# A change to a kernel

A Trainium2 kernel in raw Bass. Each change is traced through the code before it is run; then its result is given, and at the end why.

## The inputs

The reference program's inputs, by name, type and shape:

~~~text
x: float32 [8, 256, 512]
cond_2048: float32 [8, 512]
L0_cond_W_emb: float32 [512, 1024]
L0_cond_b_emb: float32 [1024]
L0_cond_g_norm: float32 [512]
L0_cond_W_qkv: float32 [512, 1536]
L0_cond_g_q: float32 [32]
L0_cond_g_k: float32 [32]
L0_cond_W_out: float32 [512, 512]
L0_ffn_norm_w: float32 [512]
L0_ffn_gate_w: float32 [32, 512]
L0_ffn_w13: float32 [32, 512, 512]
L0_ffn_w2: float32 [32, 256, 512]
L0_ffn_shared_gate_w: float32 [512, 256]
L0_ffn_shared_up_w: float32 [512, 256]
L0_ffn_shared_down_w: float32 [256, 512]
~~~

## The kernel

This version passes the check below. Parts that the changes do not touch are left out, as marked.

~~~python
from contextlib import ExitStack
import concourse.bass as bass
from concourse import mybir
F32 = mybir.dt.float32
I32 = mybir.dt.int32
U32 = mybir.dt.uint32
ALU = mybir.AluOpType
ACT = mybir.ActivationFunctionType
AX_X = mybir.AxisListType.X
P = 128
NB, SEQ, D = 8, 256, 512
KC = D // P
HEADS, DH = 16, 32
# ... lines 14 to 21 stand in the diff
CH = CAP // P
SH = NTOK // CAP
W1N, W2N = KC * 2 * I, IC * D
WN = W1N + W2N
# ... lines 26 to 43 stand in the diff
        return not first
    if off == 1:
        return not last
# ... lines 47 to 54 stand in the diff
    eng.wait_ge(sem, value)
def adaln_moe_kernel(nc, x, cond, W_emb, b_emb, g_norm, W_qkv, g_q, g_k, W_out, norm_w, gate_w, w13, w2,
                     w_gate, w_up, w_down, out):
    xn_d = nc.dram_tensor("xn_scratch", [NTOK, D], F32).ap()
    tab_d = nc.dram_tensor("slot_table", [E * CAP, 1], I32).ap()
    eo_d = nc.dram_tensor("expert_rows", [NTOK + E * CAP, D], F32).ap()
# ... lines 61 to 64 left out
    with ExitStack() as ctx:
        def sb(name, shape, dt=F32):
            return ctx.enter_context(nc.sbuf_tensor(name, shape, dt))
        def pb(name, shape):
            return ctx.enter_context(nc.psum_tensor(name, shape, F32))
        def sem(name):
            return ctx.enter_context(nc.semaphore(name))
        x_all = sb("x_all", [P, NT, D])
        wqkv = sb("wqkv", [P, KC, 3 * D])
        wout = sb("wout", [P, KC, D])
# ... lines 75 to 83 left out
        gqk = sb("gqk", [P, 3])
        nw = sb("nw", [P, D])
        gate_rows = sb("gate_rows", [E, D])
        gateT = sb("gateT", [P, KC, E])
        ident = sb("ident", [P, P])
# ... lines 89 to 92 left out
        zeros_f = sb("zeros_f", [P, 2, D])
        zeros_i = sb("zeros_i", [P, P], I32)
        xsq = sb("xsq", [P, D])
        ssx = sb("ssx", [P, 2])
        rsx = sb("rsx", [P, 2])
        xs = sb("xs", [P, 2, D])
        xmT = sb("xmT", [P, 2, KC, P])
        sq = sb("sq", [P, D])
        ss = sb("ss", [P, HEADS])
        rs = sb("rs", [P, HEADS])
        eps_x, eps_h, eps_kq = sb("eps_x", [P, 1]), sb("eps_h", [P, 1]), sb("eps_kq", [P, HEADS])
        minus_half = sb("minus_half", [P, HEADS])
# ... lines 105 to 118 stand in the diff
        xn = sb("xn", [P, 2, D])
        xnT = sb("xnT", [P, KC, P])
        lg = sb("lg", [P, NT, E])
        top8 = sb("top8", [P, NT, 8])
# ... lines 123 to 128 left out
        onehot = probs[:, :, :, :].rearrange("p a i n -> p (a i n)").rearrange("p (t k e) -> p t k e", t=NT, k=TOPK)
# ... lines 130 to 147 left out
        xrows = wqkv[:, :, 0:D]
        xTs = sb("xTs", [P, KC, P])
        sg = sb("sg", [P, I])
        hid = sb("hid", [P, I])
        hidT = sb("hidT", [P, IC, P])
        orow = sb("orow", [P, D])
# ... lines 154 to 160 stand in the diff
        psG1 = psS[:, 0, 0, :, :].rearrange("p a n -> p (a n)")
        psXT = psS[:, 0, 1, :, :].rearrange("p a (c n) -> p (a c) n", n=P)
        psG2 = psS[:, 1, 0, :, :].rearrange("p a n -> p (a n)")
        psHT = psS[:, 1, 1, 0, :].rearrange("p (c n) -> p c n", n=P)
        x_loaded = sem("x_loaded")
        emb_loaded, wemb_loaded, wqkv_loaded, wout_loaded = (sem(f"{n}_loaded") for n in ("emb", "wemb", "wqkv", "wout"))
        small_loaded, gate_loaded = sem("small_loaded"), sem("gate_loaded")
        zeros_set, ident_raw, consts_ready, table_cleared = sem("zeros_set"), sem("ident_raw"), sem("consts_ready"), sem("table_cleared")
        embT_ps, embT_sb, ss_ps, ss_added, mod_step, mod_ready = (sem(n) for n in ("embT_ps", "embT_sb", "ss_ps", "ss_added", "mod_step", "mod_ready"))
# ... lines 170 to 179 stand in the diff
        rows_in = [sem(f"rows_in{c}") for c in range(CH)]
        idx_copied, w_loaded = sem("idx_copied"), sem("w_loaded")
        xt_done, xTs_ready, g1_done, sg_ready, hid_ready, ht_done, hidT_ready, g2_done, orow_ready, orow_stored, orow_free = (
            sem(n) for n in ("xt_done", "xTs_ready", "g1_done", "sg_ready", "hid_ready", "ht_done", "hidT_ready", "g2_done", "orow_ready", "orow_stored", "orow_free"))
        slot_copied, acc_step, acc_done = sem("slot_copied"), sem("acc_step"), sem("acc_done")
        rows_c_in = [sem(f"rows_c_in{a}") for a in range(2)]
        rows_s_in = [sem(f"rows_s_in{a}") for a in range(2)]
        out_stored = sem("out_stored")
        eo_zeroed, pool_passed, xn_free = sem("eo_zeroed"), sem("pool_passed"), sem("xn_free")
        x_eps, h_eps, kq_eps = sem("x_eps"), sem("h_eps"), sem("kq_eps")
        ws_loaded, eo_complete, gqk_ready, scat_copied, slots_ready, cnt_step, w_step = (
            sem(n) for n in ("ws_loaded", "eo_complete", "gqk_ready", "scat_copied", "slots_ready", "cnt_step", "w_step"))
        block = ctx.enter_context(nc.Block())
        def batches(eng, body):
            body(0, True, False, False)
            with eng.Fori(1, NB - 2) as b:
# ... lines 196 to 205 left out
        def steps_of(eng, j, e):
            if e is None:
                return j * CH - 1, j * CH, CH
            before = eng.value_load(meta[0:1, e, 0:1], min_val=SH * CH - 1, max_val=(SH + E) * CH)
            return before, before + 1, eng.value_load(meta[0:1, e, 1:2], min_val=2, max_val=CH)
        def n_kq(b):
            return 4 * b
        @block.sync
        def _(sp):
            sp.dma_start(x_all[:, 0:TPB, :], x_t[0:TPB].rearrange("t p d -> p t d")).then_inc(x_loaded, 16)
# ... lines 216 to 218 left out
            sp.dma_start(wout[:, :, :], W_out.rearrange("(k p) n -> p k n", p=P)).then_inc(wout_loaded, 16)
            for b in range(1, NB):
                sp.wait_ge(x_loaded, 16 * b)
                sp.dma_start(x_all[:, TPB * b:TPB * (b + 1), :],
                             x_t[TPB * b:TPB * (b + 1)].rearrange("t p d -> p t d")).then_inc(x_loaded, 16)
# ... lines 224 to 254 left out
            def body(j, e, fetch):
                before, s, n = steps_of(sp, j, e)
# ... lines 257 to 287 left out
            def finish(i, more):
                for a in range(2):
                    sp.wait_ge(acc_done, 2 * i + a + 1)
                    sp.dma_start(out_t[2 * i + a], x_all[:, 2 * i + a, :]).then_inc(out_stored, 16)
# ... lines 292 to 298 left out
        def _(pool):
            def pool_wait(sem, value):
                wait(pool, sem, value)
                if not isinstance(value, int):
                    pool.sem_inc(pool_passed, 1)
            pool.memset(zeros_i[:, :], 0).then_inc(zeros_set, 1)
            pool.memset(zeros_f[:, :, :], 0.0).then_inc(zeros_set, 1)
            pool.memset(ident[:, :], 0.0).then_inc(ident_raw, 1)
# ... lines 307 to 311 left out
            pool_wait(ident_raw, 5)
            pool.affine_select(out=ident[:, :], in_=ident[:, :], compare_op=ALU.not_equal, fill=1.0, base=0,
                               pattern=[[-1, P]], channel_multiplier=1).then_inc(consts_ready, 1)
            pool.affine_select(out=tri[:, :], in_=ones[:, :], compare_op=ALU.is_ge, fill=0.0, base=-1,
                               pattern=[[1, P]], channel_multiplier=-1).then_inc(consts_ready, 1)
            pool.dma_start(bemb[:, :], b_emb.rearrange("(k p) -> p k", p=P),
# ... lines 318 to 324 stand in the diff
            pool.dma_start(gate_rows[:, :], gate_w).then_inc(gate_loaded, 16)
            pool_wait(zeros_set, 2)
            pool.dma_start(tab_d.rearrange("(p n) a -> p (n a)", p=P), zeros_i[:, :]).then_inc(table_cleared, 16)
            def rsqrt(out, squares, width, plus_eps, eps_added, done, n):
                pool_wait(done, n)
                pool.tensor_scalar(plus_eps[:, :], squares, width * EPS, None, ALU.add).then_inc(eps_added, 1)
                pool_wait(eps_added, n + 1)
                pool.tensor_tensor(out, plus_eps[:, :], minus_half[:, 0:plus_eps.shape[1]], ALU.pow).then_inc(done, 1)
            def input_rs(b, t):
                tile = TPB * b + t
                pool_wait(xsq_done, tile + 1)
                pool_wait(xs_ready, tile - 1)
                rsqrt(rsx[:, t:t + 1], ssx[:, t:t + 1], D, eps_x, x_eps, rsx_done, tile)
            def product_rs(kind, b, t):
# ... lines 339 to 345 stand in the diff
                    pool_wait(kq_ss, n + 1)
                    pool_wait(kq_hat, n)
                    rsqrt(rs[:, :], ss[:, :], DH, eps_kq, kq_eps, kq_rs, n)
# ... lines 349 to 366 stand in the diff
                        pool_wait(xt_done, (j - 1) * CH + c + 1)
                    pool.dma_start(xrows[:, c, :], xn_t[j * CH + c]).then_inc(rows_in[c], 16)
            pool_wait(xn_stored, 16 * NT)
            shared_rows(0)
            shared_rows(1)
            pool_wait(scat_ready, 1)
            pool_wait(table_cleared, 16)
            GROUP = 4
            with pool.Fori(0, NT // GROUP) as i:
                pool.tensor_copy(scat_cur[:, :, :], scat_i[:, bass.ds(i * GROUP, GROUP), :]).then_inc(scat_copied, 1)
                pool.tensor_copy(tok_cur[:, :], tok_id[:, bass.ds(i * GROUP, GROUP)]).then_inc(scat_copied, 1)
                pool_wait(scat_copied, 2 * i + 2)
# ... lines 379 to 384 left out
                pool_wait(scattered, 16 * GROUP * TOPK * (i + 1))
# ... lines 386 to 388 left out
            def gather(e):
                pool_wait(rows_in[CH - 1], 16 * (SH + e))
                pool.tensor_copy(idx_cur[:, :], idx_all[:, bass.ds(e * CH, CH)]).then_inc(idx_copied, 1)
                pool_wait(idx_copied, e + 1)
# ... lines 393 to 396 left out
                before = pool.value_load(meta[0:1, e, 0:1], min_val=SH * CH - 1, max_val=(SH + E) * CH)
                for c in range(CH):
                    pool_wait(xt_done, (prev + c + 2) if c < 2 else before + 1)
# ... lines 400 to 402 left out
            pool_wait(idx_ready, 1)
            pool_wait(meta_ready, 1)
# ... lines 405 to 407 left out
            pool_wait(eo_complete, 1)
            def gather_slots(i, a, tile):
                if i is not None:
                    pool_wait(acc_done, 2 * i + a + 1)
                pool.tensor_copy(slot_cur[:, a, :], slot_i[:, tile, :]).then_inc(slot_copied, 1)
                pool_wait(slot_copied, tile + 1)
# ... lines 414 to 423 left out
        def _(pe):
            def transposes(dst, src, k=KC, rows=P, width=P):
                for i in range(k):
                    last = pe.transpose(dst[:, i, 0:rows], src[:, i * width:(i + 1) * width], ident[0:rows, 0:rows])
                return last
            pe.wait_ge(consts_ready, 2)
            pe.wait_ge(emb_loaded, 16)
            transposes(psP[:, 0, :, :], emb[:, :], rows=NB).then_inc(embT_ps, 1)
            pe.wait_ge(gate_loaded, 16)
            transposes(psP[:, 1, :, :], gate_rows[:, :], rows=E).then_inc(gateT_ps, 1)
            pe.wait_ge(embT_sb, 1)
            pe.wait_ge(wemb_loaded, 16)
            for j in range(2 * KC):
                for k in range(KC):
                    mm = pe.matmul(psF[:, j * NB:(j + 1) * NB], wemb[:, k, j * P:(j + 1) * P], embT[:, k, :],
# ... lines 439 to 475 stand in the diff
                    for k in range(KC):
                        mm = pe.matmul(psP[:, bank, 0, 0:E], xnT[:, k, :], gateT[:, k, :], start=(k == 0), stop=(k == KC - 1))
                    mm.then_inc(rt_ps, 1)
            def product(lhsT, rhs):
                for k in range(KC):
                    mm = pe.matmul(psF[:, :], lhsT[:, k, :], rhs[:, k, :], start=(k == 0), stop=(k == KC - 1))
                return mm
            def big(task, b, psF_free):
                kind, off, t = task
                tile = TPB * (b + off) + t
# ... lines 486 to 493 stand in the diff
                    product(xmT[:, t, :, :], wqkv[:, :, j * D:(j + 1) * D]).then_inc(v_ps if kind == "v" else kq_ps, 1)
            def psF_copied(b, u, first, last):
                while True:
                    u -= 1
# ... lines 498 to 541 stand in the diff
                        big(BIG[u], b, psF_copied(b, u, first, last))
                scores(b, 0)
                for u in range(UNITS):
                    n = UNITS * b + u
                    if u + 1 < UNITS:
# ... lines 547 to 550 left out
                    else:
                        transposed_probs(u)
                        product_of(u)
# ... lines 554 to 577 stand in the diff
                for c in range(KC):
                    mm = pe.matmul(psG1, xTs[:, c, :], w[:, c * 2 * I:(c + 1) * 2 * I], start=(c == 0), stop=(c == KC - 1))
                mm.then_inc(g1_done, 1)
# ... lines 581 to 583 left out
            def step_down(k, w):
# ... lines 585 to 588 left out
                for c in range(IC):
                    mm = pe.matmul(psG2, hidT[:, c, :], w[:, W1N + c * D:W1N + (c + 1) * D], start=(c == 0), stop=(c == IC - 1))
                mm.then_inc(g2_done, 1)
# ... lines 592 to 594 left out
            def expert(j, e, last):
                before, s, n = steps_of(pe, j, e)
# ... lines 597 to 640 left out
            pe.matmul(psO[:, :], ones[:, :], mask[:, :, :].rearrange("p t e -> p (t e)"), start=True, stop=True).then_inc(pos_ps, 1)
# ... lines 642 to 645 left out
            pe.transpose(psP[:, 0, 0, :], tab_f[:, :], ident[:, :]).then_inc(tabT_ps, 1)
# ... lines 647 to 652 left out
        def _(act):
            def input_square(b, t):
                tile = TPB * b + t
                wait(act, x_loaded, 16 * (b + 1))
                wait(act, rsx_done, tile - 1)
                wait(act, xsq_done, tile)
                act.activation(xsq[:, :], x_all[:, tile, :], ACT.Square, accum_out=ssx[:, t:t + 1]).then_inc(xsq_done, 1)
            def product_read(kind, b, t):
# ... lines 661 to 691 stand in the diff
            act.activation(embT[:, :, :], psP[:, 0, :, 0:NB], ACT.Copy).then_inc(embT_sb, 1)
            act.wait_ge(gateT_ps, 1)
# ... lines 694 to 718 stand in the diff
                        product_read(kind, b + off, t)
                exps(0)
                for u in range(UNITS):
                    if u == 0:
                        exps(u + 1)
                        product_task(u)
                        probs_read(u)
                    else:
                        probs_read(u)
                        if u + 1 < UNITS:
                            exps(u + 1)
                        product_task(u)
                    for kind, off, t, bank in SMALL[u]:
                        if exists(b, off, first, last, before_last):
                            small_read(kind, b + off, t, bank)
# ... lines 734 to 742 stand in the diff
                act.wait_ge(xt_done, k + 1)
                act.activation(xTs[:, :, :], psXT, ACT.Copy).then_inc(xTs_ready, 1)
            def step(k, more=True):
# ... lines 746 to 749 left out
            def expert(j, e, last):
                before, s, n = steps_of(act, j, e)
                step(s)
                if e is None:
                    for c in range(1, CH):
                        step(s + c, not (last and c == CH - 1))
# ... lines 756 to 776 left out
        def _(dve):
            def input_scale(b, t):
                tile = TPB * b + t
                wait(dve, rsx_done, tile + 1)
                wait(dve, xT_ps, tile - 1)
# ... lines 782 to 806 stand in the diff
                    wait(dve, xT_ps, tile + 1)
                    for k in range(KC):
# ... lines 809 to 823 stand in the diff
            dve.tensor_scalar(gnorm[:, :], gnorm[:, :], float(D) ** 0.5, None, ALU.mult).then_inc(mod_step, 1)
            dve.wait_ge(ss_added, 1)
            dve.wait_ge(mod_step, 1)
            dve.scalar_tensor_tensor(out=scale_m[:, :, :], in0=ss_emb[:, 0:KC, :].rearrange("p k b -> p b k"), scalar=1.0,
                                     in1=gnorm[:, :].unsqueeze(1).to_broadcast([P, NB, KC]),
                                     op0=ALU.add, op1=ALU.mult).then_inc(mod_ready, 1)
            dve.tensor_copy(shift_m[:, :, :], ss_emb[:, KC:2 * KC, :].rearrange("p k b -> p b k")).then_inc(mod_ready, 1)
            dve.tensor_scalar(nw[:, :], nw[:, :], float(D) ** 0.5, None, ALU.mult).then_inc(nw_ready, 1)
            dve.scalar_tensor_tensor(out=gqk[:, 2:3], in0=gqk[:, 0:1], scalar=float(DH) ** 0.5, in1=gqk[:, 1:2],
                                     op0=ALU.mult, op1=ALU.mult).then_inc(gqk_ready, 1)
            dve.wait_ge(mod_ready, 2)
            dve.wait_ge(nw_ready, 1)
# ... lines 836 to 899 stand in the diff
            def out_rows(k):
                if isinstance(k, int) and k < 0:
                    return
# ... lines 903 to 910 left out
            dve.wait_ge(lg_ready, NT)
# ... lines 912 to 928 left out
            dve.reduce_sum(mask[:, :, :], onehot[:, :, :, :].rearrange("p t k e -> p t e k"), AX_X).then_inc(mask_ready, 1)
# ... lines 930 to 933 left out
            for t in range(NT):
                dve.wait_ge(rt_step, 4 + t)
                dve.tensor_tensor(carry[:, t + 1, :], carry[:, t, :], psO[:, t * E:(t + 1) * E], ALU.add).then_inc(rt_step, 1)
            done = 4 + NT
            dve.wait_ge(rt_step, done)
            dve.tensor_tensor(pos[:, :, :], psF[:, :].rearrange("p (t e) -> p t e", e=E), carry[:, 0:NT, :], ALU.add).then_inc(rt_step, 1)
            dve.wait_ge(rt_step, done + 1)
            dve.tensor_tensor(onehot[:, :, :, :], onehot[:, :, :, :], pos[:, :, :].unsqueeze(2).to_broadcast([P, NT, TOPK, E]),
                              ALU.mult).then_inc(rt_step, 1)
# ... lines 943 to 982 left out
            def expert(j, e, last):
                before, s, n = steps_of(dve, j, e)
# ... lines 985 to 1011 left out
            with dve.Fori(0, NT // 2) as i:
                for a in range(2):
# ... lines 1014 to 1017 left out
                    for k in range(TOPK):
                        dve.wait_ge(acc_step, TOPK * tile + k + 1)
                        add = dve.scalar_tensor_tensor(out=x_all[:, tile, :], in0=rows_c[:, a, k, :], scalar=w_all[:, tile, k:k + 1],
# ... lines 1021 to 1039 left out
~~~

## The check

Each version is built for the chip and then run in the instruction-level simulator with its race detector on. The run must end, and the outputs must be finite and agree with the reference within bounds. A version can fail by a data race, a semaphore race, a deadlock, NaN or inf, wrong values, a read of memory that it has not written, or a refusal by the build. The simulator fills memory that was never written with NaN and refuses most reads of bytes that still belong to an earlier tile.

## Change 1, to the kernel above

~~~diff
--- before.py
+++ after.py
@@ -14,8 +14,10 @@
 TPB = SEQ // P
 NT = NB * TPB
 NTOK = NB * SEQ
-HPG = P // DH
-UNITS = TPB * HEADS // HPG
+HPC = P // DH
+HPU = 2
+UNITS = HEADS // HPU
+BLK = HPU * TPB
 E, I, TOPK = 32, 256, 4
 IC = I // P
 CAP = 2 * NTOK * TOPK // E
@@ -26,18 +28,18 @@
 WBUF = 3
 EPS = 1e-6
 SKIP = 1 << 20
-BIG = [("k", 1, 0), ("op", -1, 1), ("q", 1, 0), ("v", 1, 0), ("k", 1, 1), ("op", 0, 0), ("q", 1, 1), ("v", 1, 1)]
+BIG = [("op", -1, 0), ("op", -1, 1), ("k", 1, 0), ("q", 1, 0), ("k", 1, 1), ("q", 1, 1), ("v", 1, 0), ("v", 1, 1)]
 SMALL = [
-    [("oT", -1, 1, 0)],
-    [("xT", 1, 1, 0), ("qT", 0, 1, 1)],
-    [("rt", -1, 0, 1), ("nT", -1, 1, 0)],
+    [("qk", 0, 2, 0)],
+    [("xT", 1, 1, 1)],
+    [("qk", 0, 3, 0), ("nT", -1, 0, 1)],
+    [("rt", -1, 0, 0), ("nT", -1, 1, 1)],
     [("rt", -1, 1, 0)],
-    [("oT", 0, 0, 0)],
-    [("xT", 2, 0, 0), ("qT", 1, 0, 1)],
-    [("nT", 0, 0, 0)],
-    [("kT", 1, 0, 0), ("kT", 1, 1, 1)],
+    [],
+    [("qk", 1, 0, 0)],
+    [("qk", 1, 1, 0), ("xT", 2, 0, 1)],
 ]
-XS = {0: (1, 1), 4: (2, 0)}
+XS = {0: (1, 1), 6: (2, 0)}
 KQ_ORDER = {("k", 0): 0, ("q", 0): 1, ("k", 1): 2, ("q", 1): 3}
 def exists(b, off, first, last, before_last):
     if off == -1:
@@ -47,8 +49,10 @@
     if off == 2:
         return not (last or before_last)
     return True
-def head_of(u, i):
-    return 2 * (u % KC // 2) + i // 2, 2 * (u % 2) + i % 2
+def two_before(tile, t):
+    return tile if t == 0 else tile - 1
+def head_of(u, a):
+    return u // 2, 2 * (u % 2) + a
 def wait(eng, sem, value):
     if isinstance(value, int) and value <= 0:
         return
@@ -105,14 +109,16 @@
         qk_hat = sb("qk_hat", [P, 4, D])
         qT = sb("qT", [P, 2, KC, P])
         kT = sb("kT", [P, KC, 2, P])
-        v_sb = sb("v_sb", [P, 2, 2 * D])
-        nmax = sb("nmax", [P, 2, HPG])
-        sums = sb("sums", [P, 2, HPG])
-        rsums = sb("rsums", [P, 2, HPG])
-        probs = sb("probs", [P, 2, HPG, SEQ])
-        probsT = sb("probsT", [P, HPG, 2, P])
-        o_sb = sb("o_sb", [P, 2, D])
-        oT = sb("oT", [P, KC, P])
+        kq_sb = sb("kq_sb", [P, D])
+        v_next = sb("v_next", [P, TPB, D])
+        v_sb = sb("v_sb", [P, TPB, D])
+        nmax = sb("nmax", [P, 2, BLK])
+        sums = sb("sums", [P, 2, BLK])
+        rsums = sb("rsums", [P, 2, BLK])
+        probs = sb("probs", [P, 2, BLK, SEQ])
+        probsT = sb("probsT", [P, HPU, TPB, SEQ])
+        oT = sb("oT", [P, TPB, KC, P])
+        h_sb = sb("h_sb", [P, D])
         hsq = sb("hsq", [P, D])
         ssh = sb("ssh", [P, 2])
         rsh = sb("rsh", [P, 2])
@@ -154,7 +160,7 @@
         rows_c = wbuf[:, :, :].rearrange("p a n -> p (a n)")[:, 0:2 * 4 * D].rearrange("p (a k n) -> p a k n", a=2, k=4)
         rows_s = xrows[:, 0:2, :]
         slot_cur = sb("slot_cur", [P, 2, TOPK], I32)
-        psS = pb("psS", [P, 2, 2, 2, SEQ])
+        psS = pb("psS", [P, 2, HPU, TPB, SEQ])
         psP = pb("psP", [P, 2, KC, P])
         psO = pb("psO", [P, D])
         psF = pb("psF", [P, D])
@@ -170,10 +176,10 @@
         gateT_ps, gateT_sb, wout_ready, gqk_step, nw_ready = (sem(n) for n in ("gateT_ps", "gateT_sb", "wout_ready", "gqk_step", "nw_ready"))
         xsq_done, rsx_done, xs_ready, xT_ps, xT_sb = (sem(n) for n in ("xsq_done", "rsx_done", "xs_ready", "xT_ps", "xT_sb"))
         kq_ps, kq_sq, kq_ss, kq_rs, kq_hat, v_ps, v_ready = (sem(n) for n in ("kq_ps", "kq_sq", "kq_ss", "kq_rs", "kq_hat", "v_ps", "v_ready"))
-        qT_ps, qT_ready, kT_ps, kT_ready = (sem(n) for n in ("qT_ps", "qT_ready", "kT_ps", "kT_ready"))
+        kq_copied, h_copied, v_moved, qk_ps, qk_ready = (sem(n) for n in ("kq_copied", "h_copied", "v_moved", "qk_ps", "qk_ready"))
         scores_ready, max_ready, exp_done, sums_read = (sem(n) for n in ("scores_ready", "max_ready", "exp_done", "sums_read"))
-        pT_ps, pT_sb0, pT_sb1, pv_done, o_ready = (sem(n) for n in ("pT_ps", "pT_sb0", "pT_sb1", "pv_done", "o_ready"))
-        oT_ps, oT_ready, h_ps, hsq_done, rsh_done, xn_ready, h_added = (sem(n) for n in ("oT_ps", "oT_ready", "h_ps", "hsq_done", "rsh_done", "xn_ready", "h_added"))
+        pT_ps, pT_sb0, pT_sb1, pv_done, probs_ready = (sem(n) for n in ("pT_ps", "pT_sb0", "pT_sb1", "pv_done", "probs_ready"))
+        oT_ready, h_ps, hsq_done, rsh_done, xn_ready, h_added = (sem(n) for n in ("oT_ready", "h_ps", "hsq_done", "rsh_done", "xn_ready", "h_added"))
         nT_ps, nT_ready, rt_ps, lg_ready, xn_stored = (sem(n) for n in ("nT_ps", "nT_ready", "rt_ps", "lg_ready", "xn_stored"))
         top_done, rt_step, wexp_in, wexp_done, mask_ready, pos_ps, w_ready = (sem(n) for n in ("top_done", "rt_step", "wexp_in", "wexp_done", "mask_ready", "pos_ps", "w_ready"))
         scat_ready, meta_ready, scattered, tab_loaded, tabf_ready, tabT_ps, idx_ready = (sem(n) for n in ("scat_ready", "meta_ready", "scattered", "tab_loaded", "tabf_ready", "tabT_ps", "idx_ready"))
@@ -318,7 +324,7 @@
                            allow_slow_non_contiguous=True).then_inc(small_loaded, 16)
             pool.dma_start(gnorm[:, :], g_norm.rearrange("(k p) -> p k", p=P),
                            allow_slow_non_contiguous=True).then_inc(small_loaded, 16)
-            for i in range(HPG):
+            for i in range(HPC):
                 pool.dma_start(gqk[i * DH:(i + 1) * DH, 0:1], g_q.rearrange("(p a) -> p a", a=1)).then_inc(small_loaded, 16)
                 pool.dma_start(gqk[i * DH:(i + 1) * DH, 1:2], g_k.rearrange("(p a) -> p a", a=1)).then_inc(small_loaded, 16)
             pool.dma_start(nw[:, :], norm_w.rearrange("(a d) -> a d", a=1).to_broadcast([P, D])).then_inc(small_loaded, 16)
@@ -339,7 +345,7 @@
                 tile = TPB * b + t
                 if kind == "op":
                     pool_wait(hsq_done, tile + 1)
-                    pool_wait(xn_ready, tile - 1)
+                    pool_wait(xn_ready, two_before(tile, t))
                     rsqrt(rsh[:, t:t + 1], ssh[:, t:t + 1], D, eps_h, h_eps, rsh_done, tile)
                 elif kind != "v":
                     n = n_kq(b) + KQ_ORDER[kind, t]
@@ -349,18 +355,21 @@
             input_rs(0, 0)
             input_rs(0, 1)
             input_rs(1, 0)
-            for t in range(TPB):
-                for kind in "kqv":
-                    product_rs(kind, 0, t)
+            for kind, _, t in BIG[2:]:
+                product_rs(kind, 0, t)
             def body(b, first, last, before_last):
+                pool_wait(v_ready, TPB * (b + 1))
+                pool_wait(pv_done, UNITS * b)
+                pool.tensor_copy(v_sb[:, :, :], v_next[:, :, :]).then_inc(v_moved, 1)
                 for u in range(UNITS):
+                    if u in XS and exists(b, XS[u][0], first, last, before_last):
+                        input_rs(b + XS[u][0], XS[u][1])
                     kind, off, t = BIG[u]
                     if exists(b, off, first, last, before_last):
                         product_rs(kind, b + off, t)
-                    if u in XS and exists(b, XS[u][0], first, last, before_last):
-                        input_rs(b + XS[u][0], XS[u][1])
             batches(pool, body)
-            product_rs("op", NB - 1, 1)
+            for t in range(TPB):
+                product_rs("op", NB - 1, t)
             def shared_rows(j):
                 for c in range(CH):
                     if not (isinstance(j, int) and j == 0):
@@ -439,37 +448,33 @@
                                    start=(k == 0), stop=(k == KC - 1))
             mm.then_inc(ss_ps, 1)
             def scores(b, u):
-                t, n = u // KC, UNITS * b + u
-                wait(pe, qT_ready, TPB * b + t + 1)
-                wait(pe, kT_ready, TPB * (b + 1))
+                n = UNITS * b + u
+                wait(pe, qk_ready, KC * b + u // 2 + 1)
                 wait(pe, exp_done, n - 1)
-                for i in range(HPG):
-                    g, row = head_of(u, i)
+                for a in range(HPU):
+                    g, row = head_of(u, a)
                     rows = slice(row * DH, (row + 1) * DH)
-                    mm = pe.matmul(psS[:, u % 2, i % 2, i // 2, :], qT[rows, t, g, :],
-                                   kT[rows, g, :, :].rearrange("p t n -> p (t n)"), start=True, stop=True)
+                    for t in range(TPB):
+                        mm = pe.matmul(psS[:, u % 2, a, t, :], qT[rows, t, g, :],
+                                       kT[rows, g, :, :].rearrange("p t n -> p (t n)"), start=True, stop=True)
                 mm.then_inc(scores_ready, 1)
             def small(task, b, u, in_loop=True):
                 kind, off, t, bank = task
                 tile = TPB * (b + off) + t
                 n = UNITS * b + u
-                if in_loop and bank is not None:
+                if in_loop:
                     wait(pe, pT_sb0 if bank == 0 else pT_sb1, n + 1)
                 if kind == "xT":
                     wait(pe, xs_ready, tile + 1)
                     transposes(psP[:, bank, :, :], xs[:, t, :]).then_inc(xT_ps, 1)
-                if kind == "oT":
-                    wait(pe, o_ready, KC * (tile + 1))
-                    transposes(psP[:, bank, :, :], o_sb[:, t, :]).then_inc(oT_ps, 1)
                 if kind == "nT":
                     wait(pe, xn_ready, tile + 1)
                     transposes(psP[:, bank, :, :], xn[:, t, :]).then_inc(nT_ps, 1)
-                if kind == "qT":
-                    wait(pe, kq_hat, n_kq(b + off) + KQ_ORDER["q", t] + 1)
-                    transposes(psP[:, bank, :, :], qk_hat[:, KQ_ORDER["q", t], :]).then_inc(qT_ps, 1)
-                if kind == "kT":
-                    wait(pe, kq_hat, n_kq(b + off) + KQ_ORDER["k", t] + 1)
-                    transposes(psP[:, bank, :, :], qk_hat[:, KQ_ORDER["k", t], :]).then_inc(kT_ps, 1)
+                if kind == "qk":
+                    wait(pe, kq_hat, n_kq(b + off) + 4)
+                    for i, m in enumerate((KQ_ORDER["q", 0], KQ_ORDER["q", 1], KQ_ORDER["k", 0], KQ_ORDER["k", 1])):
+                        tr = pe.transpose(psP[:, bank, i, :], qk_hat[:, m, t * P:(t + 1) * P], ident[:, :])
+                    tr.then_inc(qk_ps, 1)
                 if kind == "rt":
                     wait(pe, nT_ready, tile + 1)
                     wait(pe, lg_ready, tile)
@@ -486,8 +491,8 @@
                 for s, v in psF_free:
                     wait(pe, s, v)
                 if kind == "op":
-                    wait(pe, oT_ready, tile + 1)
-                    product(oT, wout).then_inc(h_ps, 1)
+                    wait(pe, oT_ready, KC * (b + off + 1))
+                    product(oT[:, t, :, :], wout).then_inc(h_ps, 1)
                 else:
                     wait(pe, xT_sb, tile + 1)
                     j = "qkv".index(kind)
@@ -498,44 +503,43 @@
                     if u < 0:
                         return [(v_ready, TPB * (b + 1))]
                     kind, off, t = BIG[u]
-                    if not exists(b, off, first, last, False):
-                        continue
-                    if kind == "op":
-                        return [(h_added, TPB * (b + off) + t + 1)]
-                    if kind == "v":
-                        return [(v_ready, TPB * (b + off) + t + 1)]
-                    return [(kq_hat, n_kq(b + off) + KQ_ORDER[kind, t] + 1)]
+                    if exists(b, off, first, last, False):
+                        return [copy_of(kind, b + off, t)]
+            def copy_of(kind, b, t):
+                if kind == "op":
+                    return h_copied, TPB * b + t + 1
+                if kind == "v":
+                    return v_ready, TPB * b + t + 1
+                return kq_copied, n_kq(b) + KQ_ORDER[kind, t] + 1
             pe.wait_ge(ss_added, 1)
             pe.wait_ge(gateT_sb, 1)
             for t in range(TPB):
                 small(("xT", 0, t, t), 0, 0, in_loop=False)
             pe.wait_ge(wqkv_loaded, 16)
             before = []
-            for t in range(TPB):
-                for kind in "kqv":
-                    big((kind, 0, t), 0, before)
-                    before = [(v_ready, t + 1)] if kind == "v" else [(kq_hat, KQ_ORDER[kind, t] + 1)]
-                if t == 0:
-                    pe.wait_ge(xT_sb, 2)
-                    small(("xT", 1, 0, 0), 0, 0, in_loop=False)
-                    small(("qT", 0, 0, 1), 0, 0, in_loop=False)
-            pe.wait_ge(xT_sb, 3)
-            pe.wait_ge(qT_ready, 1)
-            small(("kT", 0, 0, 0), 0, 0, in_loop=False)
-            small(("kT", 0, 1, 1), 0, 0, in_loop=False)
+            for kind, _, t in BIG[2:]:
+                big((kind, 0, t), 0, before)
+                before = [copy_of(kind, 0, t)]
+            small(("xT", 1, 0, 1), 0, 0, in_loop=False)
+            small(("qk", 0, 0, 0), 0, 0, in_loop=False)
+            pe.wait_ge(qk_ready, 1)
+            small(("qk", 0, 1, 0), 0, 0, in_loop=False)
             pe.wait_ge(wout_ready, 1)
             def body(b, first, last, before_last):
                 def transposed_probs(u):
                     n = UNITS * b + u
-                    wait(pe, exp_done, n + 1)
+                    wait(pe, probs_ready, n + 1)
                     if u:
-                        for kind, off, t, bank in SMALL[u - 1]:
-                            if bank is not None and exists(b, off, first, last, before_last):
-                                done = {"oT": oT_ready, "xT": xT_sb, "nT": nT_ready, "qT": qT_ready, "kT": kT_ready, "rt": lg_ready}[kind]
-                                wait(pe, done, TPB * (b + off) + t + 1)
-                    for i in range(HPG):
-                        for c in range(TPB):
-                            tr = pe.transpose(psP[:, i // 2, (i % 2) * 2 + c, :], probs[:, u % 2, i, c * P:(c + 1) * P], ident[:, :])
+                        held = [(k, b + off, t) for k, off, t, _ in SMALL[u - 1] if exists(b, off, first, last, before_last)]
+                    else:
+                        held = [("qk", b, 1)] + ([] if last else [("xT", b + 1, 0)])
+                    for kind, bb, t in held:
+                        done = {"xT": xT_sb, "nT": nT_ready, "qk": qk_ready, "rt": lg_ready}[kind]
+                        wait(pe, done, (KC if kind == "qk" else TPB) * bb + t + 1)
+                    for a in range(HPU):
+                        for t in range(TPB):
+                            for c in range(TPB):
+                                tr = pe.transpose(psP[:, a, c * TPB + t, :], probs[:, u % 2, a * TPB + t, c * P:(c + 1) * P], ident[:, :])
                     tr.then_inc(pT_ps, 1)
                 def product_of(u):
                     if exists(b, BIG[u][1], first, last, before_last):
@@ -554,24 +558,23 @@
                     for task in SMALL[u]:
                         if exists(b, task[1], first, last, before_last):
                             small(task, b, u)
-                    wait(pe, o_ready, n)
                     wait(pe, pT_sb0, n + 1)
                     wait(pe, pT_sb1, n + 1)
-                    wait(pe, v_ready, TPB * (b + 1))
-                    for i in range(HPG):
-                        g, row = head_of(u, i)
-                        h = g * HPG + row
-                        at = i * DH
+                    wait(pe, v_moved, b + 1)
+                    wait(pe, oT_ready, KC * b + u // 2)
+                    for a in range(HPU):
+                        g, row = head_of(u, a)
+                        h = g * HPC + row
                         for c in range(TPB):
-                            mm = pe.matmul(psO[:, at:at + DH], probsT[:, i, c, :],
-                                           v_sb[:, b % 2, c * D + h * DH:c * D + (h + 1) * DH],
-                                           start=(c == 0), stop=(c == TPB - 1))
+                            mm = pe.matmul(psO[row * DH:(row + 1) * DH, 0:SEQ], v_sb[:, c, h * DH:(h + 1) * DH],
+                                           probsT[:, a, c, :], start=(c == 0), stop=(c == TPB - 1))
                     mm.then_inc(pv_done, 1)
             batches(pe, body)
-            small(("oT", -1, 1, 0), NB, 0, in_loop=False)
-            big(("op", -1, 1), NB, [(h_added, NT - 1)])
-            small(("rt", -1, 0, 1), NB, 0, in_loop=False)
-            small(("nT", -1, 1, 0), NB, 0, in_loop=False)
+            big(("op", -1, 0), NB, [(h_copied, NT - TPB)])
+            big(("op", -1, 1), NB, [(h_copied, NT - 1)])
+            small(("nT", -1, 0, 1), NB, 0, in_loop=False)
+            small(("rt", -1, 0, 0), NB, 0, in_loop=False)
+            small(("nT", -1, 1, 1), NB, 0, in_loop=False)
             small(("rt", -1, 1, 0), NB, 0, in_loop=False)
             def step_gate_up(k, w):
                 wait(pe, xTs_ready, k + 1)
@@ -661,31 +664,33 @@
                 tile = TPB * b + t
                 if kind == "v":
                     wait(act, v_ps, tile + 1)
-                    act.activation(v_sb[:, b % 2, t * D:(t + 1) * D], psF[:, :], ACT.Copy).then_inc(v_ready, 1)
+                    wait(act, v_moved, b)
+                    act.activation(v_next[:, t, :], psF[:, :], ACT.Copy).then_inc(v_ready, 1)
                 elif kind == "op":
                     wait(act, h_ps, tile + 1)
-                    wait(act, rsh_done, tile - 1)
+                    wait(act, xn_ready, tile)
+                    act.activation(h_sb[:, :], psF[:, :], ACT.Copy).then_inc(h_copied, 1)
+                    wait(act, h_copied, tile + 1)
+                    wait(act, rsh_done, two_before(tile, t))
                     wait(act, hsq_done, tile)
-                    act.activation(hsq[:, :], psF[:, :], ACT.Square, accum_out=ssh[:, t:t + 1]).then_inc(hsq_done, 1)
+                    act.activation(hsq[:, :], h_sb[:, :], ACT.Square, accum_out=ssh[:, t:t + 1]).then_inc(hsq_done, 1)
                 else:
                     n = n_kq(b) + KQ_ORDER[kind, t]
                     wait(act, kq_ps, n + 1)
+                    wait(act, kq_hat, n)
+                    act.activation(kq_sb[:, :], psF[:, :], ACT.Copy).then_inc(kq_copied, 1)
+                    wait(act, kq_copied, n + 1)
                     wait(act, kq_ss, n)
-                    act.activation(sq[:, :], psF[:, :], ACT.Square).then_inc(kq_sq, 1)
+                    act.activation(sq[:, :], kq_sb[:, :], ACT.Square).then_inc(kq_sq, 1)
             def small_read(kind, b, t, bank):
                 tile = TPB * b + t
-                if kind == "oT":
-                    wait(act, oT_ps, tile + 1)
-                    act.activation(oT[:, :, :], psP[:, bank, :, :], ACT.Copy).then_inc(oT_ready, 1)
                 if kind == "nT":
                     wait(act, nT_ps, tile + 1)
                     act.activation(xnT[:, :, :], psP[:, bank, :, :], ACT.Copy).then_inc(nT_ready, 1)
-                if kind == "qT":
-                    wait(act, qT_ps, tile + 1)
-                    act.activation(qT[:, t, :, :], psP[:, bank, :, :], ACT.Copy, scale=gqk[:, 2:3]).then_inc(qT_ready, 1)
-                if kind == "kT" and t == 1:
-                    wait(act, kT_ps, tile + 1)
-                    act.activation(kT[:, :, t, :], psP[:, bank, :, :], ACT.Copy).then_inc(kT_ready, 1)
+                if kind == "qk":
+                    wait(act, qk_ps, KC * b + t + 1)
+                    act.activation(qT[:, :, t, :], psP[:, bank, 0:TPB, :], ACT.Copy, scale=gqk[:, 2:3])
+                    act.activation(kT[:, t, :, :], psP[:, bank, TPB:2 * TPB, :], ACT.Copy).then_inc(qk_ready, 1)
             input_square(0, 0)
             input_square(0, 1)
             act.wait_ge(embT_ps, 1)
@@ -694,25 +699,24 @@
             act.activation(gateT[:, :, :], psP[:, 1, :, 0:E], ACT.Copy).then_inc(gateT_sb, 1)
             input_square(1, 0)
             act.wait_ge(gqk_ready, 1)
-            for t in range(TPB):
-                for kind in "kqv":
-                    product_read(kind, 0, t)
-                if t == 0:
-                    small_read("qT", 0, 0, 1)
-            small_read("kT", 0, 1, 1)
+            for kind, _, t in BIG[2:]:
+                product_read(kind, 0, t)
+            small_read("qk", 0, 0, 0)
+            small_read("qk", 0, 1, 0)
             def body(b, first, last, before_last):
                 def exps(u):
                     n = UNITS * b + u
                     wait(act, max_ready, n + 1)
                     wait(act, pT_ps, n - 1)
                     wait(act, sums_read, n - 1)
-                    for i in range(HPG):
-                        ex = act.activation(probs[:, u % 2, i, :], psS[:, u % 2, i % 2, i // 2, :], ACT.Exp,
+                    for i in range(BLK):
+                        ex = act.activation(probs[:, u % 2, i, :], psS[:, u % 2, i // TPB, i % TPB, :], ACT.Exp,
                                             bias=nmax[:, u % 2, i:i + 1], accum_out=sums[:, u % 2, i:i + 1])
                     ex.then_inc(exp_done, 1)
                 def probs_read(u):
                     wait(act, pT_ps, UNITS * b + u + 1)
-                    act.activation(probsT[:, 2:4, :, :].rearrange("p i c n -> p (i c) n"), psP[:, 1, :, :], ACT.Copy).then_inc(pT_sb1, 1)
+                    act.activation(probsT[:, 1, :, :].rearrange("p c n -> p (c n)"),
+                                   psP[:, 1, :, :].rearrange("p c n -> p (c n)"), ACT.Copy).then_inc(pT_sb1, 1)
                 def product_task(u):
                     kind, off, t = BIG[u]
                     if exists(b, off, first, last, before_last):
@@ -734,9 +738,10 @@
                     if u in XS and exists(b, XS[u][0], first, last, before_last):
                         input_square(b + XS[u][0], XS[u][1])
             batches(act, body)
-            small_read("oT", NB - 1, 1, 0)
-            product_read("op", NB - 1, 1)
-            small_read("nT", NB - 1, 1, 0)
+            for t in range(TPB):
+                product_read("op", NB - 1, t)
+            for t in range(TPB):
+                small_read("nT", NB - 1, t, 1)
             act.wait_ge(wexp_in, 1)
             act.activation(wexp[:, :, :], wexp[:, :, :], ACT.Exp).then_inc(wexp_done, 1)
             def rows_turned(k):
@@ -782,25 +787,25 @@
                 dve.tensor_scalar(xs[:, t, :], x_all[:, tile, :], rsx[:, t:t + 1], None, ALU.mult).then_inc(xs_ready, 1)
             def product_read(kind, b, t):
                 tile = TPB * b + t
-                if kind == "v":
-                    return
                 if kind == "op":
+                    wait(dve, h_copied, tile + 1)
+                    dve.tensor_tensor(x_all[:, tile, :], h_sb[:, :], x_all[:, tile, :], ALU.add).then_inc(h_added, 1)
                     wait(dve, rsh_done, tile + 1)
-                    wait(dve, xn_free, tile - 1)
-                    wait(dve, nT_ps, tile - 1)
-                    dve.scalar_tensor_tensor(out=xn[:, t, :], in0=psF[:, :], scalar=rsh[:, t:t + 1], in1=nw[:, :],
+                    wait(dve, xn_free, two_before(tile, t))
+                    wait(dve, nT_ps, two_before(tile, t))
+                    dve.scalar_tensor_tensor(out=xn[:, t, :], in0=h_sb[:, :], scalar=rsh[:, t:t + 1], in1=nw[:, :],
                                              op0=ALU.mult, op1=ALU.mult).then_inc(xn_ready, 1)
-                    dve.tensor_tensor(x_all[:, tile, :], psF[:, :], x_all[:, tile, :], ALU.add).then_inc(h_added, 1)
-                    return
-                m = KQ_ORDER[kind, t]
-                n = n_kq(b) + m
-                wait(dve, kq_sq, n + 1)
-                wait(dve, kq_rs, n)
-                dve.reduce_sum(ss[:, :], sq[:, :].rearrange("p (h d) -> p h d", d=DH), AX_X).then_inc(kq_ss, 1)
-                wait(dve, kq_rs, n + 1)
-                wait(dve, qT_ps if kind == "q" else kT_ps, TPB * (b - 1) + t + 1)
-                dve.tensor_tensor(qk_hat[:, m, :].rearrange("p (h d) -> p h d", d=DH), psF[:, :].rearrange("p (h d) -> p h d", d=DH),
-                                  rs[:, :].unsqueeze(2).to_broadcast([P, HEADS, DH]), ALU.mult).then_inc(kq_hat, 1)
+                elif kind != "v":
+                    m = KQ_ORDER[kind, t]
+                    n = n_kq(b) + m
+                    wait(dve, kq_sq, n + 1)
+                    wait(dve, kq_rs, n)
+                    dve.reduce_sum(ss[:, :], sq[:, :].rearrange("p (h d) -> p h d", d=DH), AX_X).then_inc(kq_ss, 1)
+                    wait(dve, kq_rs, n + 1)
+                    wait(dve, qk_ps, KC * b)
+                    dve.tensor_tensor(qk_hat[:, m, :].rearrange("p (h d) -> p h d", d=DH),
+                                      kq_sb[:, :].rearrange("p (h d) -> p h d", d=DH),
+                                      rs[:, :].unsqueeze(2).to_broadcast([P, HEADS, DH]), ALU.mult).then_inc(kq_hat, 1)
             def small_read(kind, b, t, bank):
                 tile = TPB * b + t
                 if kind == "xT":
@@ -809,15 +814,12 @@
                         ts = dve.tensor_scalar(xmT[:, t, k, :], psP[:, bank, k, :], scale_m[:, b, k:k + 1],
                                                shift_m[:, b, k:k + 1], ALU.mult, ALU.add)
                     ts.then_inc(xT_sb, 1)
-                if kind == "kT" and t == 0:
-                    wait(dve, kT_ps, tile + 1)
-                    dve.tensor_copy(kT[:, :, t, :], psP[:, bank, :, :]).then_inc(kT_ready, 1)
                 if kind == "rt":
                     wait(dve, rt_ps, tile + 1)
                     dve.tensor_copy(lg[:, tile, :], psP[:, bank, 0, 0:E]).then_inc(lg_ready, 1)
             input_scale(0, 0)
             input_scale(0, 1)
-            dve.wait_ge(small_loaded, 16 * (3 + 2 * HPG))
+            dve.wait_ge(small_loaded, 16 * (3 + 2 * HPC))
             dve.wait_ge(ss_ps, 1)
             dve.tensor_tensor(ss_emb[:, :, :], psF[:, 0:2 * KC * NB].rearrange("p (j b) -> p j b", b=NB),
                               bemb[:, :].unsqueeze(2).to_broadcast([P, 2 * KC, NB]), ALU.add).then_inc(ss_added, 1)
@@ -836,64 +838,66 @@
             small_read("xT", 0, 0, 0)
             small_read("xT", 0, 1, 1)
             input_scale(1, 0)
-            for t in range(TPB):
-                for kind in "kqv":
-                    product_read(kind, 0, t)
-                if t == 0:
-                    small_read("xT", 1, 0, 0)
+            for kind, _, t in BIG[2:]:
+                product_read(kind, 0, t)
+            small_read("xT", 1, 0, 1)
             dve.wait_ge(wout_loaded, 16)
             dve.wait_ge(consts_ready, 2)
             for k in range(KC):
                 tt = dve.tensor_tensor(wout[:, k, k * P:(k + 1) * P], wout[:, k, k * P:(k + 1) * P], ident[:, :], ALU.add)
             tt.then_inc(wout_ready, 1)
-            small_read("kT", 0, 0, 0)
             def body(b, first, last, before_last):
                 def row_max(u):
                     n = UNITS * b + u
                     wait(dve, scores_ready, n + 1)
                     wait(dve, exp_done, n - 1)
-                    dve.tensor_reduce(nmax[:, u % 2, :].rearrange("p (g r) -> p g r", g=2),
-                                      psS[:, u % 2, :, :, :].rearrange("p r g n -> p g r n"), AX_X, ALU.max,
-                                      negate=True).then_inc(max_ready, 1)
+                    dve.tensor_reduce(nmax[:, u % 2, :].rearrange("p (a t) -> p a t", a=HPU), psS[:, u % 2, :, :, :],
+                                      AX_X, ALU.max, negate=True).then_inc(max_ready, 1)
+                def normalise(u):
+                    n = UNITS * b + u
+                    wait(dve, exp_done, n + 1)
+                    wait(dve, probs_ready, n - 1)
+                    dve.reciprocal(rsums[:, u % 2, :], sums[:, u % 2, :]).then_inc(sums_read, 1)
+                    wait(dve, sums_read, n + 1)
+                    for i in range(BLK):
+                        ts = dve.tensor_scalar(probs[:, u % 2, i, :], probs[:, u % 2, i, :], rsums[:, u % 2, i:i + 1], None, ALU.mult)
+                    ts.then_inc(probs_ready, 1)
                 def probs_read(u):
                     wait(dve, pT_ps, UNITS * b + u + 1)
-                    dve.tensor_copy(probsT[:, 0:2, :, :].rearrange("p i c n -> p (i c) n"), psP[:, 0, :, :]).then_inc(pT_sb0, 1)
+                    dve.tensor_copy(probsT[:, 0, :, :].rearrange("p c n -> p (c n)"),
+                                    psP[:, 0, :, :].rearrange("p c n -> p (c n)")).then_inc(pT_sb0, 1)
                 def product_task(u):
+                    if u < 0:
+                        return
                     kind, off, t = BIG[u]
                     if exists(b, off, first, last, before_last):
                         product_read(kind, b + off, t)
                 row_max(0)
+                normalise(0)
                 for u in range(UNITS):
                     n = UNITS * b + u
+                    if u:
+                        probs_read(u)
                     if u + 1 < UNITS:
                         row_max(u + 1)
-                    if u == 0:
-                        product_task(u)
+                    product_task(u - 1)
+                    if u + 1 < UNITS:
+                        normalise(u + 1)
+                    if not u:
                         probs_read(u)
-                    else:
-                        probs_read(u)
-                        product_task(u)
                     for kind, off, t, bank in SMALL[u]:
                         if exists(b, off, first, last, before_last):
                             small_read(kind, b + off, t, bank)
-                    t = u // KC
-                    tile = TPB * b + t
-                    wait(dve, exp_done, n + 1)
-                    dve.reciprocal(rsums[:, u % 2, :], sums[:, u % 2, :]).then_inc(sums_read, 1)
-                    wait(dve, sums_read, n + 1)
-                    wait(dve, pv_done, n + 1)
-                    wait(dve, oT_ps, tile - 1)
-                    g0, row0 = head_of(u, 0)
-                    heads = o_sb[:, t, :].rearrange("p (g r d) -> p g r d", g=KC, d=DH)[:, g0:g0 + 2, row0:row0 + 2, :]
-                    dve.tensor_tensor(heads, psO[:, 0:HPG * DH].rearrange("p (g r d) -> p g r d", g=2, d=DH),
-                                      rsums[:, u % 2, :].rearrange("p (g r) -> p g r", g=2).unsqueeze(3).to_broadcast([P, 2, 2, DH]),
-                                      ALU.mult).then_inc(o_ready, 1)
+                    if u % 2:
+                        wait(dve, pv_done, n + 1)
+                        dve.tensor_copy(oT[:, :, u // 2, :], psO[:, 0:SEQ].rearrange("p (t n) -> p t n", n=P)).then_inc(oT_ready, 1)
                     if u in XS and exists(b, XS[u][0], first, last, before_last):
                         input_scale(b + XS[u][0], XS[u][1])
             batches(dve, body)
-            product_read("op", NB - 1, 1)
-            small_read("rt", NB - 1, 0, 1)
-            small_read("rt", NB - 1, 1, 0)
+            for t in range(TPB):
+                product_read("op", NB - 1, t)
+            for t in range(TPB):
+                small_read("rt", NB - 1, t, 0)
             def hidden(k):
                 wait(dve, sg_ready, k + 1)
                 dve.tensor_tensor(hid[:, :], psG1[:, I:2 * I], sg[:, :], ALU.mult).then_inc(hid_ready, 1)
~~~

### Trace

1. Hunks in order.
 - Constants: HPC=4, HPU=2, UNITS=8, BLK=4; new BIG, SMALL, XS; `two_before`, `head_of`.
 - Buffers: `kq_sb`, `v_next`, `h_sb` added; `v_sb`, `oT`, `probsT` reshaped; `o_sb` dropped.
 - `psS` is [P,2,2,2,256] as before; six semaphores leave and six arrive.
 - Pool: loop counts, `xn_ready` wait values, `v_sb` copy, `input_rs` moved up.
 - PE: scores, `qk` transposes, op product, psF waits, prologue, `transposed_probs`, PV, tail.
 - ACT: copies out of psF, `qk` reads, exps, tail.
 - DVE: op and kq reads, `normalise`, odd-unit `oT` copy, tail.

2. Space and shapes. SBUF change per partition: +2K kq_sb, +4K v_next, -4K v_sb, -4K o_sb, +2K oT, +2K h_sb, so +2 KiB. The full total cannot be formed. `onehot` needs 16·4·32 = 2048 elements, and `probs` gives 2·4·256 = 2048. The `psG*` views keep their shapes.

3. Scores. Unit u uses g=u//2, rows 2(u%2)+a, and writes psS[u%2,a], exactly one 2 KiB bank. Could two row tiles meet in one bank? Bank (u%2,a) always gets row 2(u%2)+a, and both t share that row, so no. Both t use `start=True` in the bank, but nothing accumulates, and `first_mm` clears bits rather than data, as the Trainium skill's PSUM page states. Reuse waits `exp_done, n - 1`.

4. qT/kT. The `qk` slots are q0, q1, k0, k1 of chunk t. ACT puts slots 0:2 in `qT[:, :, t, :]` and 2:4 in `kT[:, t, :, :]`, both [P,2,128]. Counts: body b starts at 4b+2. Chunk 2 comes at u=0 (4b+3) and chunk 3 at u=2 (4b+4). scores(b,4), for u+1 at u=3, waits 4b+3, and scores(b,6) waits 4b+4. Overwrite of chunk 0 at u=6 follows `qk_ps`; the PE finished scores 0 and 1 earlier, since matmuls complete in program order per the Trainium skill's tensor page.

5. qk_hat. Batch b+1's first write is DVE `product_task(2)` at u=3, behind `wait(dve, qk_ps, KC * b)` with the later batch number, 4(b+1). The last transpose of batch b is at u=2, before it. At u=6 the PE needs 4(b+1)+4; DVE supplies this with `product_task(5)` in the same iteration, needing only `row_max(7)` first. That needs scores 7. The exact order in the printed gap for u+1<UNITS is left out, but scores precede the SMALL tasks.

6. Softmax. `normalise(u)` waits exp_done n+1, takes the reciprocal, waits `sums_read, n + 1`, scales four blocks and raises `probs_ready`; the transposes wait n+1. ACT rewrites probs[u%2] after `pT_ps, n - 1`, hence after unit n-2's scaling and transposes. Does DVE's u=0 order stall? `normalise(1)` precedes `probs_read(0)`. ACT's `exps(1)` comes first at u=0 and needs max 8b+2, pT_ps 8b and sums_read 8b, all available. It closes.

7. Transposed layout. psP[a, 2c+t] holds keys c by queries t; the flat copy makes probsT[:,a,c,t·128+n]. PV has lhsT v_sb [128,32], rhs [128,256] and out psO[32·row.., 0:256]. Start partitions are 0/32/64/96, the legal column tiles. Each head has its own quadrant, so `start=(c == 0)` clears no other head's bits. Even u fills quadrants 0 and 1, odd u 2 and 3; DVE then copies after pv_done n+1 into `oT[:, :, u // 2, :]`, where partition row·32+d of chunk g is feature h·32+d, matching `wout`. The next pair waits `oT_ready, KC * b + u // 2`.

8. oT overwrite. Op(b-1,1) reads oT at u=1, and DVE writes chunk 0 at the end of u=1 after pv_done 8b+2. PE issues that PV after product_of(1), so completion order protects it. Probes of op counts: oT_ready 4(b-1+1)=4b holds from u=7 before.

9. psP holds. u=0 waits qk_ready 4b+2 and xT_sb 2(b+1)+1, matching SMALL[7] and the prologue (qk_ready 2, xT_sb 3). In the last batch xT is dropped, as it was never produced. u=4 waits lg_ready and nT_ready for SMALL[3]. SMALL tasks wait on pT_sb0/1 for their own bank. The two `rt` and two `nT` tasks serialise through nT_ready and lg_ready; xnT's rewrite follows nT_ps, after the earlier `rt` matmuls.

10. V. ACT writes v_next for batch b+1 after `v_moved` b+1; Pool copies after v_ready 2(b+1) and pv_done 8b; PV waits v_moved b+1. No cycle appears: Pool's previous body ends at kq and XS work, all finished by others without v_moved b+1.

11. psF. Body start waits v_ready 2(b+1), the last product of the previous round or prologue. In the first body u=2 skips both absent ops and falls back to that value. Tail: h_copied 14, then 15; the last body's op1 gives 2·6+2 = 14. ACT's copies are the only readers after this.

12. The h chain, middle body. ACT u=0 copies op0, and Pool runs `input_rs` then op0's rsqrt. Could moving `input_rs` lock? It needs ACT's square at the end of u=0, which waits on nothing from op0's rsqrt. DVE adds and writes xn at u=1; ACT op1 at u=1 waits xn_ready of op0, and DVE reaches that after row_max(2), which needs only earlier work. h_sb rewrite waits `xn_ready, tile`, issued after the add on the same DVE queue. xn slots: nT_ps at 2(b-1) covers the previous batch for both t.

13. `xn_free` is stricter for t=0, tile instead of tile-1. Its producer is left out. If it signals each stored tile, the previous tile's signal needs nothing newer. `pool_passed` has no printed consumer; these lines cannot settle either.

14. kq_sb: rewrite waits `kq_hat, n`; Square waits `kq_copied, n + 1`; DVE multiplies after kq_rs. Pool's order k0,q0,k1,q1 equals KQ_ORDER. xmT: t=1 is rewritten at u=1 and t=0 at u=7, after v0 at u=6; the PE issued all readers before those transposes.

15. Tail. PE op0, op1, nT, rt, nT, rt; ACT op, op, nT, nT; DVE op, op, rt, rt. Banks are 1 for nT and 0 for rt in all. Each wait has an earlier producer.

16. Weighing. No printed line yields a race or a cycle. The riskiest new access is the oT chunk-0 write beside op(b-1,1)'s read, closed by `wait(dve, pv_done, n + 1)`. Residual doubt lies with the unseen `xn_free` producer and the space total. The forecast is that the version passes.

Verdict before the run: it passes the check (chance of passing: 83 in 100).

### Result

The version passed the check.

## Why change 1 passed

A near version deadlocked:

~~~text
DeadlockException: Deadlock detected!
simulate(): machine quiescent with 18 timeline(s) still parked — deadlock:
  Core 0: DVE waits for PE, PE waits for DVE.
  The program has branches, so an instruction said to be still to come may never run.
  Core 0: DVE is stuck at I-3973 (TensorScalarPtr, kernel.py:812): xT_ps (Sem125) is 3 and must be >= 4. PE I-1277 (Matmult, kernel.py:434) would add 1, but comes 3 instructions aft
~~~

From that version to this one (the hunks that bear on the fault; 5 others are left out):

~~~diff
--- before.py
+++ after.py
@@ -31,6 +31,6 @@
 BIG = [("op", -1, 0), ("op", -1, 1), ("k", 1, 0), ("q", 1, 0), ("k", 1, 1), ("q", 1, 1), ("v", 1, 0), ("v", 1, 1)]
 SMALL = [
-    [("qk", 0, 2, 0), ("xT", 1, 1, 1)],
-    [],
+    [("qk", 0, 2, 0)],
+    [("xT", 1, 1, 1)],
     [("qk", 0, 3, 0), ("nT", -1, 0, 1)],
     [("rt", -1, 0, 0), ("nT", -1, 1, 1)],
~~~

The fragile place is the hand-off of `xs` for tile 3 in the first body. `XS = {0: (1, 1), ...}` makes DVE run `input_scale(1, 1)`, which raises `xs_ready` to 4, at the end of unit 0, after the `SMALL[0]` reads. PE's `xT` transpose needs `wait(pe, xs_ready, tile + 1)`, that is 4, and then raises `xT_ps` from 3 to 4.

The near version listed `("xT", 1, 1, 1)` in `SMALL[0]`. DVE then reached `small_read("xT", ...)` and its `wait(dve, xT_ps, tile + 1)` before its own `input_scale`. PE waited for the scale, and DVE for the transpose. The message shows this: DVE at a TensorScalarPtr with `xT_ps` 3, needing 4, and PE waiting for DVE. The PE semaphore is not printed; `xs_ready` is likely.

The passing version puts the task in `SMALL[1]`, after the scale in queue order. The other pair also holds: `XS[6]` precedes the `xT` in `SMALL[7]`. The rule comes from the code: a producer queued behind its own consumer's wait on one engine can never run. The `two_before` waits and the moved `input_rs` do not enter this cycle; what they cure is not shown by this message.

On a chip. No chip run of this version is shown, and a pass in the simulator leaves that open.

The trace in hindsight. The forecast was right, but no step compares `XS[0]` with the unit of the `xT` task. Step 9 counts `xT_sb` and step 12 looks at Pool's `input_rs`; neither follows `xs_ready` to `xT_ps`, and step 16 names another place as riskiest.

Step 5, "needing only row_max(7) first": false. At u=6 `probs_read(6)` also precedes `product_task(5)`, and that task has its own `kq_sq`, `kq_rs` and `qk_ps` waits.

Step 11, "ACT's copies are the only readers after this": false. DVE later reads `psF` in the `pos` addition.

Step 13 rested on left-out lines. The pass settles the `xn_free` doubt for the simulator, and the SBUF total, left unformed in step 2, for the build.

To carry over. When a change rewrites a static per-unit schedule, check on each engine that the step producing a tile is queued before that engine's own wait for a result computed from that tile, here `input_scale` from `XS` against the `xT` entry in `SMALL`.
